# Reordered front-end trigonometry, a new timetable for the early second-layer products, and a pipelined final normalisation

A Trainium2 kernel in Tile, reviewed for correctness before it was run.

## The reference

~~~python
import numpy as np
import jax
import jax.numpy as jnp
def _softmax(x, axis=-1):
    return jax.nn.softmax(x, axis=axis)
def _gelu(x):
    return jax.nn.gelu(x, approximate=True)
def _silu(x):
    return jax.nn.silu(x)
def _sigmoid(x):
    return jax.nn.sigmoid(x)
def _layernorm(x, axis=-1, eps=1e-05):
    m = jnp.mean(x, axis=axis, keepdims=True)
    v = jnp.var(x, axis=axis, keepdims=True)
    return (x - m) / jnp.sqrt(v + eps)
def _scatter_add(tgt, idx, src, axis=0):
    return tgt.at[idx].add(src)
def _segment_sum(src, seg, n):
    return jax.ops.segment_sum(src, seg, n)
kernel_name = 'mk_gnn_resnorm_d1_gnn_r8_2b60a8'
def setup_inputs(seed: int=0):
    np.random.seed(seed)
    _w = jnp.asarray
    def _rec_inputs():
        import jax
        import jax.numpy as jnp
        _gk = jax.random.key(seed)
        x = -8.776e-05 + 1 * jax.random.normal(jax.random.fold_in(_gk, 1), (1250, 512), jnp.float32)
        src = jax.random.randint(jax.random.fold_in(_gk, 2), (40000,), 0, 1250, jnp.int32)
        dst = jax.random.randint(jax.random.fold_in(_gk, 3), (40000,), 0, 1250, jnp.int32)
        _o = jnp.argsort(dst, stable=True)
        src = src[_o]
        dst = dst[_o]
        edge_attr_3 = -0.000369394 + 0.57735 * jax.random.normal(jax.random.fold_in(_gk, 11), (40000, 3), jnp.float32)
        edge_weight = jax.random.uniform(jax.random.fold_in(_gk, 13), (40000,), jnp.float32, 0.0, 1.39999)
        return (x, src, dst, edge_attr_3, edge_weight)
    x, src, dst, edge_attr_3, edge_weight = _rec_inputs()
    def _L0_gnn_setup():
        import jax, jax.numpy as jnp
        import numpy as np
        N_NODES = 1250
        N_EDGES = 20000
        R_CUT = 1.4415
        N_RBF = 20
        def silu(x):
            return x * jax.nn.sigmoid(x)
        def _painn_block(x, edge_index, edge_attr1, edge_attr2, W1, b1, W2, b2, W3, b3, U, V, Wu1, bu1, Wu2, bu2):
            src, dst = (edge_index[0], edge_index[1])
            E = src.shape[0]
            x_j = x[src]
            v_j = x_j[:, :384].reshape(E, 128, 3)
            s_j = x_j[:, 384:]
            s_j = silu(s_j @ W1 + b1) @ W3 + b3
            r = edge_attr2[:, None]
            n = jnp.arange(1, N_RBF + 1, dtype=x.dtype)
            rbf = jnp.sqrt(2.0 / R_CUT) * jnp.sin(n * jnp.pi * r / R_CUT) / r
            cutoff = 0.5 * (jnp.cos(jnp.pi * r / R_CUT) + 1.0) * (r < R_CUT)
            edge_basis = rbf * cutoff @ W2 + b2
            split = s_j * edge_basis
            s1, s2, s3 = (split[:, :128], split[:, 128:256], split[:, 256:])
            v_msg = v_j * s1[:, :, None] + s3[:, :, None] * edge_attr1[:, None, :]
            msg = jnp.concatenate([v_msg.reshape(E, 384), s2], axis=1)
            x = x + jax.ops.segment_sum(msg, dst, num_segments=N_NODES)
            x_j = x[src]
            v = x_j[:, :384].reshape(E, 3, 128)
            v = v @ U
            v_V = v @ V
            v = v.reshape(E, 128, 3)
            v_V = v_V.reshape(E, 128, 3)
            norm = jnp.linalg.norm(v_V, axis=2)
            s = x_j[:, 384:]
            h = silu(jnp.concatenate([norm, s], axis=1) @ Wu1 + bu1) @ Wu2 + bu2
            s1, s2, s3 = (h[:, :128], h[:, 128:256], h[:, 256:])
            v = v * s1[:, :, None]
            dot = jnp.einsum('ijk,ijk->ij', v, v_V)
            scal = dot + s3
            msg = jnp.concatenate([v.reshape(E, 384), scal], axis=1)
            x = x + jax.ops.segment_sum(msg, dst, num_segments=N_NODES)
            return x
        key = jax.random.key(seed)
        ks = jax.random.split(key, 12)
        x = jax.random.normal(ks[0], (N_NODES, 512), jnp.float32)
        edge_index = jax.random.randint(ks[1], (2, N_EDGES), 0, N_NODES, dtype=jnp.int64)
        ea1 = jax.random.normal(ks[2], (N_EDGES, 3), jnp.float32)
        edge_attr1 = ea1 / jnp.linalg.norm(ea1, axis=1, keepdims=True)
        edge_attr2 = jax.random.uniform(ks[3], (N_EDGES,), jnp.float32) * 1.3 + 0.1
        def lin(k, fi, fo):
            return (jax.random.normal(k, (fi, fo), jnp.float32) / np.sqrt(fi)).astype(jnp.float32)
        return {'x': x, 'edge_index': edge_index, 'edge_attr1': edge_attr1, 'edge_attr2': edge_attr2, 'W1': lin(ks[4], 128, 128), 'b1': jnp.zeros(128, jnp.float32), 'W2': lin(ks[5], 20, 384), 'b2': jnp.zeros(384, jnp.float32), 'W3': lin(ks[6], 128, 384), 'b3': jnp.zeros(384, jnp.float32), 'U': lin(ks[7], 128, 128), 'V': lin(ks[8], 128, 128), 'Wu1': lin(ks[9], 256, 128), 'bu1': jnp.zeros(128, jnp.float32), 'Wu2': lin(ks[10], 128, 384), 'bu2': jnp.zeros(384, jnp.float32)}
    _L0_gnn_all = _L0_gnn_setup()
    _L0_gnn_in = {k: v for k, v in _L0_gnn_all.items() if k in ('W1', 'b1', 'W2', 'b2', 'W3', 'b3', 'U', 'V', 'Wu1', 'bu1', 'Wu2', 'bu2')}
    del _L0_gnn_all
    return {'x': x, 'src': src, 'dst': dst, 'edge_attr_3': edge_attr_3, 'edge_weight': edge_weight, 'L0_gnn_W1': _L0_gnn_in['W1'], 'L0_gnn_b1': _L0_gnn_in['b1'], 'L0_gnn_W2': _L0_gnn_in['W2'], 'L0_gnn_b2': _L0_gnn_in['b2'], 'L0_gnn_W3': _L0_gnn_in['W3'], 'L0_gnn_b3': _L0_gnn_in['b3'], 'L0_gnn_U': _L0_gnn_in['U'], 'L0_gnn_V': _L0_gnn_in['V'], 'L0_gnn_Wu1': _L0_gnn_in['Wu1'], 'L0_gnn_bu1': _L0_gnn_in['bu1'], 'L0_gnn_Wu2': _L0_gnn_in['Wu2'], 'L0_gnn_bu2': _L0_gnn_in['bu2']}
def reference(x, src, dst, edge_attr_3, edge_weight, L0_gnn_W1, L0_gnn_b1, L0_gnn_W2, L0_gnn_b2, L0_gnn_W3, L0_gnn_b3, L0_gnn_U, L0_gnn_V, L0_gnn_Wu1, L0_gnn_bu1, L0_gnn_Wu2, L0_gnn_bu2):
    import jax
    import jax.numpy as jnp
    def _L0_gnn_ref(x, edge_index, edge_attr1, edge_attr2, W1, b1, W2, b2, W3, b3, U, V, Wu1, bu1, Wu2, bu2):
        import jax, jax.numpy as jnp
        import numpy as np
        N_NODES = 1250
        N_EDGES = 20000
        R_CUT = 1.4415
        N_RBF = 20
        def silu(x):
            return x * jax.nn.sigmoid(x)
        def _painn_block(x, edge_index, edge_attr1, edge_attr2, W1, b1, W2, b2, W3, b3, U, V, Wu1, bu1, Wu2, bu2):
            src, dst = (edge_index[0], edge_index[1])
            E = src.shape[0]
            x_j = x[src]
            v_j = x_j[:, :384].reshape(E, 128, 3)
            s_j = x_j[:, 384:]
            s_j = silu(s_j @ W1 + b1) @ W3 + b3
            r = edge_attr2[:, None]
            n = jnp.arange(1, N_RBF + 1, dtype=x.dtype)
            rbf = jnp.sqrt(2.0 / R_CUT) * jnp.sin(n * jnp.pi * r / R_CUT) / r
            cutoff = 0.5 * (jnp.cos(jnp.pi * r / R_CUT) + 1.0) * (r < R_CUT)
            edge_basis = rbf * cutoff @ W2 + b2
            split = s_j * edge_basis
            s1, s2, s3 = (split[:, :128], split[:, 128:256], split[:, 256:])
            v_msg = v_j * s1[:, :, None] + s3[:, :, None] * edge_attr1[:, None, :]
            msg = jnp.concatenate([v_msg.reshape(E, 384), s2], axis=1)
            x = x + jax.ops.segment_sum(msg, dst, num_segments=N_NODES)
            x_j = x[src]
            v = x_j[:, :384].reshape(E, 3, 128)
            v = v @ U
            v_V = v @ V
            v = v.reshape(E, 128, 3)
            v_V = v_V.reshape(E, 128, 3)
            norm = jnp.linalg.norm(v_V, axis=2)
            s = x_j[:, 384:]
            h = silu(jnp.concatenate([norm, s], axis=1) @ Wu1 + bu1) @ Wu2 + bu2
            s1, s2, s3 = (h[:, :128], h[:, 128:256], h[:, 256:])
            v = v * s1[:, :, None]
            dot = jnp.einsum('ijk,ijk->ij', v, v_V)
            scal = dot + s3
            msg = jnp.concatenate([v.reshape(E, 384), scal], axis=1)
            x = x + jax.ops.segment_sum(msg, dst, num_segments=N_NODES)
            return x
        return _painn_block(x, edge_index, edge_attr1, edge_attr2, W1, b1, W2, b2, W3, b3, U, V, Wu1, bu1, Wu2, bu2)
    edge_index = jnp.stack([src, dst])
    x = _layernorm(x + _L0_gnn_ref(x, edge_index, edge_attr_3, edge_weight, L0_gnn_W1, L0_gnn_b1, L0_gnn_W2, L0_gnn_b2, L0_gnn_W3, L0_gnn_b3, L0_gnn_U, L0_gnn_V, L0_gnn_Wu1, L0_gnn_bu1, L0_gnn_Wu2, L0_gnn_bu2), axis=-1)
    return x
_drawn_inputs = setup_inputs
def setup_inputs(seed=0):
    import zlib
    import numpy as np
    out = dict(_drawn_inputs(seed))
    spreads = {'L0_gnn_b1': (0.0, 0.1),
     'L0_gnn_b2': (0.0, 0.347),
     'L0_gnn_b3': (0.0, 0.1),
     'L0_gnn_bu1': (0.0, 2.0),
     'L0_gnn_bu2': (0.0, 2.0)}
    factors = {}
    for name, (base, spread) in spreads.items():
        noise = np.random.default_rng([zlib.crc32(name.encode()), seed]).standard_normal(out[name].shape)
        drawn = base * np.exp(spread * noise) if base else spread * noise
        out[name] = jnp.asarray(drawn.astype(out[name].dtype))
    for name, factor in factors.items():
        out[name] = (out[name] * factor).astype(out[name].dtype)
    return out
~~~

## The kernel before

This version passed the check below.

Parts that the change does not touch are left out, as marked.

~~~python
import math
from contextlib import ExitStack
import numpy as np
import concourse.bass as bass
import concourse.tile as tile
from concourse import mybir
from concourse._compat import with_exitstack
F32 = mybir.dt.float32
F16 = mybir.dt.float16
BF16 = mybir.dt.bfloat16
F32R = mybir.dt.float32r
I32 = mybir.dt.int32
AF = mybir.ActivationFunctionType
ALU = mybir.AluOpType
AX = mybir.AxisListType
PSUM = bass.MemoryType.PSUM
P = 128
C = 128
V = 3 * C
R_CUT = 1.4415
N_RBF = 20
EPS = 1e-05
MAGIC = 12582912.0
TWO_PI = float(np.nextafter(np.float32(2.0 * math.pi), np.float32(0.0)))
NORM = 0.5 * math.sqrt(2.0 / R_CUT)
FEAT = 32
BIAS_ROWS = 33
CHUNK = 512
TPC = CHUNK // P
CPG = 4
SHARE = 16
MARGIN = 8
WIN = SHARE + 2 * MARGIN
GSPAN = CPG * SHARE
REACH = GSPAN - SHARE + WIN
KEPT = P - 2 * MARGIN
LOW = 256
PARTS = 5
PACK = 4096.0
REC = 8
GROUP = 4
LEAD = 3
LAG = 2
# ... lines 44 to 69 left out
):
# ... lines 71 to 73 left out
    NB = -(-n_nodes // P)
    tail = n_nodes - (NB - 1) * P
    NCH = -(-n_edges // CHUNK)
    NGR = -(-NCH // CPG)
    NCP = NGR * CPG
# ... lines 79 to 84 left out
    const = ctx.enter_context(tc.tile_pool(name="const", bufs=1))
    fields = ctx.enter_context(tc.tile_pool(name="fields", bufs=1))
    sh.counts = fields.tile([P, NB, NGR * GSPAN + REACH - GSPAN], F16, name="counts")
# ... lines 88 to 92 left out
    front = front_scope.enter_context(tc.tile_pool(name="front", bufs=1))
    ps_front = front_scope.enter_context(tc.tile_pool(name="ps_front", bufs=1, space=PSUM))
# ... lines 95 to 107 left out
    def numbers(shape, pattern, base, step, name):
        t = const.tile(shape, F32, name=name)
# ... lines 110 to 116 left out
    dst_r = front.tile([NCP, CHUNK], I32, name="dst_r")
    nc.gpsimd.memset(dst_r[unfilled:, :], inside)
    load_edges(dst_r, dst)
    sh.store = const.tile([P, NB * width * 3 // 2], F32, name="store")
    sh.xt = sh.store[:, : NB * width].rearrange("p (b f) -> p b f", f=width)
    last = n_nodes + MARGIN - (NB - 1) * P
    warm = const.tile([P, 1], F32, name="warm")
# ... lines 124 to 133 left out
    diff = front.tile([P, P], I32)
# ... lines 135 to 141 left out
    def load(engine, ap, shape, name):
        t = const.tile(shape, F32, name=name)
# ... lines 144 to 151 left out
    bias_f = front.tile([BIAS_ROWS, V + 2 * C], F32, name="bias_f")
# ... lines 153 to 164 left out
    w2_sb = const.tile([P, V], F32)
# ... lines 166 to 179 left out
    ident = const.tile([P, P], F32)
    nc.vector.tensor_scalar(ident, diff, 0.0, None, op0=ALU.is_equal)
    share = front.tile([NCP, 1], F32)
# ... lines 183 to 185 left out
    ones = const.tile([P, P], F32)
    nc.vector.memset(ones, 1.0)
    sh.ones_r = const.tile([BIAS_ROWS, P], F32R, name="ones_r")
# ... lines 189 to 191 left out
    row_i = front.tile([P, 1], I32)
    nc.vector.tensor_copy(row_i, part)
    nc.vector.tensor_scalar(row_i, row_i, -WIN, None, op0=ALU.bitwise_and)
    place = front.tile([P, 3], F32)
# ... lines 196 to 205 left out
    sh.sel = const.tile([P, 2, P], F32, name="sel")
    for k in range(2):
        nc.vector.tensor_scalar(sh.sel[:, k, :], lane, place[:, k : k + 1], None, op0=ALU.is_equal)
    local_r = front.tile([NCP, CHUNK], F32)
    nc.vector.tensor_scalar(local_r, dst_r, share, None, op0=ALU.subtract)
    ends = front.tile([NCP, 2], F32)
    nc.vector.tensor_reduce(ends[:, 0:1], local_r, AX.X, ALU.min)
    nc.vector.tensor_reduce(ends[:, 1:2], local_r, AX.X, ALU.max)
    misses = front.tile([NCP, 1], F32)
# ... lines 215 to 218 left out
    missed_i = fields.tile([1, 1], I32)
    missed = ps_front.tile([1, 1], F32)
    nc.tensor.matmul(missed, misses, ones[:NCP, 0:1], start=True, stop=True)
    nc.vector.tensor_copy(missed_i, missed)
    sh.local = fields.tile([P, NGR, TPC * CPG], F32, name="local")
    sh.weight = fields.tile([P, NGR, TPC * CPG], F32, name="weight")
    sh.attr = fields.tile([P, NGR, TPC * CPG, 3], F32, name="attr")
    sh.src_i = fields.tile([P, NGR, TPC * CPG], I32, name="src_i")
    sh.src_f = fields.tile([P, NGR, TPC * CPG], F32, name="src_f")
    def by_tile(ps, t, col, per, to):
        tp = ps.tile([P, TPC, P], F32, name="tp", bufs=2)
# ... lines 230 to 237 left out
    def turn_s(b0, n):
        tp = ps_front.tile([P, 4 * P], F32, name="xs", bufs=2)
        for b in range(n):
            nc.tensor.transpose(tp[:, b * P : (b + 1) * P], sh.xt[:, b0 + b, V:], ident)
        s_t = front.tile([C, 4 * P], F32, name="s_t", bufs=3)
        nc.vector.tensor_copy(s_t[:, : n * P], tp[:, : n * P])
        s_ts.append(s_t)
    def inner_layer(s_t, b0, n):
        hp = ps_front.tile([C, 4 * P], F32, name="hp", bufs=2)
# ... lines 247 to 259 left out
    sh.bias = const.tile([BIAS_ROWS, V + 2 * C], F32R, name="bias")
# ... lines 261 to 269 left out
    with in_windows.Else():
        general(tc, sh)
def places(sh, b):
    low = MARGIN if b == 0 else 0
    return low, min(P, sh.n_nodes + MARGIN - b * P), b * P - MARGIN + low
def by_sixteen(n):
    whole = n // 16 * 16
    return [(first, end) for first, end in ((0, whole), (whole, n)) if end > first]
# ... lines 278 to 288 left out
def turns(nc, rbf, r, half_n, n):
    ratio = rbf.tile([P, n], F32, name="ratio")
    nc.vector.tensor_scalar(ratio, r, 1.0 / R_CUT, 1.0, op0=ALU.mult, op1=ALU.min)
    turn = rbf.tile([P, n, N_RBF + 1], F32, name="turn")
# ... lines 293 to 298 left out
    whole = rbf.tile([P, n, N_RBF + 1], F32, name="whole")
# ... lines 300 to 302 left out
def waves(nc, rbf, turn, n):
    wave = rbf.tile([P, n, N_RBF + 1], F32, name="wave")
    nc.scalar.activation(wave, turn, AF.Sin, scale=TWO_PI)
    return wave
def damp(nc, rbf, r, wave, basis, n):
    inv = rbf.tile([P, n], F32, name="inv")
    nc.vector.reciprocal(inv, r)
    nc.vector.scalar_tensor_tensor(inv, r, R_CUT, inv, op0=ALU.is_lt, op1=ALU.mult)
    cut = rbf.tile([P, n], F32, name="cut")
# ... lines 312 to 318 left out
def second_table(tc, sh):
    nc = tc.nc
    NB, width, x1, ident = sh.NB, sh.width, sh.x1, sh.ident
    with tc.tile_pool(name="upd1", bufs=1) as one, tc.tile_pool(
        name="upd2", bufs=1
    ) as two, tc.tile_pool(name="ps_upd", bufs=1, space=PSUM) as ps_upd:
        vu = one.tile([P, NB, V], F32)
        vv = one.tile([P, NB, V], F32)
        s_t = one.tile([C, NB, P], F32)
        length = one.tile([P, NB, C], F32)
        for b in range(NB):
            tp = ps_upd.tile([P, 4, P], F32, name="tp", bufs=2)
            for i in range(4):
                nc.tensor.transpose(tp[:, i, :], x1[:, b, i * C : (i + 1) * C], ident)
            x_t = two.tile([P, 3, P], F32)
            nc.vector.tensor_copy(x_t, tp[:, :3, :])
            nc.scalar.copy(s_t[:, b, :], tp[:, 3, :])
            vu_p = ps_upd.tile([P, 3, C], F32)
            vut_p = ps_upd.tile([C, 3, P], F32)
# ... lines 338 to 344 left out
            vu_t = two.tile([C, 3, P], F32)
            nc.vector.tensor_copy(vu_t, vut_p)
            vv_p = ps_upd.tile([P, 3, C], F32)
# ... lines 348 to 351 left out
            square = two.tile([P, V], F32)
# ... lines 353 to 357 left out
        for b in range(NB):
            np_ = ps_upd.tile([P, P], F32, name="tp", bufs=2)
            nc.tensor.transpose(np_, length[:, b, :], ident)
            n_t = two.tile([C, P], F32)
            nc.vector.tensor_copy(n_t, np_)
            hp = ps_upd.tile([C, P], F32)
            nc.tensor.matmul(hp, sh.wu1_sb[:, 0, :], n_t, start=True, stop=False)
            nc.tensor.matmul(hp, sh.wu1_sb[:, 1, :], s_t[:, b, :], start=False, stop=True)
            h_t = two.tile([C, P], F32)
            nc.scalar.activation(h_t, hp, AF.Silu, bias=sh.bu1_sb)
            sp = ps_upd.tile([P, 2, C], F32)
# ... lines 369 to 372 left out
            s13 = two.tile([P, 2, C], F32)
            nc.vector.tensor_add(s13, sp, sh.bu2_sb)
            row = two.tile([P, width], F32)
# ... lines 376 to 380 left out
            prod = two.tile([P, V], F32)
            nc.vector.tensor_mul(prod, row[:, :V], vv[:, b, :])
            dot = two.tile([P, C], F32)
# ... lines 384 to 388 left out
def normalize(tc, sh, pool, row, y, low, high, node):
    nc = tc.nc
    stats = pool.tile([P, 6], F32, name="stats")
    nc.vector.bn_stats(stats, row)
    moments = pool.tile([P, 2], F32, name="moments")
    nc.vector.bn_aggr(moments, stats)
    scale = pool.tile([P, 1], F32, name="scale")
# ... lines 396 to 401 left out
    for i, j in by_sixteen(high - low):
        nc.sync.dma_start(sh.out[node + i : node + j, :], y[low + i : low + j, :])
def first_table(tc, sh):
    nc = tc.nc
    NB = sh.NB
    with tc.tile_pool(name="node1", bufs=1) as one, tc.tile_pool(
        name="node2", bufs=2
    ) as two, tc.tile_pool(name="ps_node", bufs=2, space=PSUM) as ps_node:
        s_t = one.tile([C, NB * P], F32)
        h_t = one.tile([C, NB * P], F32)
        for b0 in range(0, NB, 4):
            n = min(4, NB - b0)
            cols = slice(b0 * P, (b0 + n) * P)
            tp = ps_node.tile([P, 4 * P], F32)
# ... lines 416 to 418 left out
            hp = ps_node.tile([C, 4 * P], F32)
            nc.tensor.matmul(hp[:, : n * P], sh.w1_sb, s_t[:, cols], start=True, stop=True)
            nc.scalar.activation(h_t[:, cols], hp[:, : n * P], AF.Silu, bias=sh.b1_sb)
        for b in range(NB):
            pp = ps_node.tile([P, V], F32)
            nc.tensor.matmul(pp, sh.ones[0:1, :], sh.b3_sb, start=True, stop=False)
            nc.tensor.matmul(pp, h_t[:, b * P : (b + 1) * P], sh.w3_sb, start=False, stop=True)
            table_row(nc, sh, pp, b, two.tile([P, V + 2 * C], F32, name="row"))
def table_row(nc, sh, pp, b, row):
    nc.scalar.copy(row[:, V:], pp[:, C:])
    nc.vector.tensor_mul(
        row[:, :V].rearrange("p (k c) -> p k c", k=3),
        sh.xt[:, b, :V].rearrange("p (c k) -> p k c", k=3),
        pp[:, None, :C].to_broadcast([P, 3, C]),
    )
    nc.sync.dma_start(sh.table1[b * P : (b + 1) * P, :], row)
def windowed(tc, sh):
    nc = tc.nc
# ... lines 437 to 439 left out
    NP = NB * P
    BANK = 512
    EPG = TPC * CPG
    ROWS = 4
    assert NP == PARTS * LOW and P == 2 * GSPAN and WIN == 2 * SHARE and NGR == 2 * NB
    assert LOW == 2 * P and PARTS * REACH <= BANK and sh.n_nodes + MARGIN <= NP
    def lanes(g, i, j):
        c = g * CPG + j
        if c >= NCH:
            return 0
        n = CHUNK if c < NCH - 1 else last_rows
        return max(0, min(P, n - i * P))
    batches = [(g, i) for g in range(NGR) for i in range(TPC) if lanes(g, i, 0)]
    NT = len(batches)
    def tiles(g, i):
        return [j for j in range(CPG) if lanes(g, i, j)]
    def runs(g, i):
        out = []
        for j in tiles(g, i):
            if out and lanes(g, i, out[-1][-1]) == lanes(g, i, j):
                out[-1].append(j)
            else:
                out.append([j])
        return [(slice(js[0], js[-1] + 1), len(js), lanes(g, i, js[0])) for js in out]
    def group_rows(g):
        return max(j + 1 for j in range(CPG) if lanes(g, 0, j)) * WIN
# ... lines 466 to 475 left out
    with tc.tile_pool(name="msg", bufs=4) as pool, tc.tile_pool(
        name="rbf", bufs=1
    ) as rbf, tc.manual_schedule(), ExitStack() as banks:
        number = pool.tile([P, LOW], F16, name="number", bufs=1)
# ... lines 480 to 483 left out
        turn = pool.tile([P, 2, N_RBF, EPG], F32, name="turn", bufs=1)
        NE = NGR * EPG
        every = sh.weight.rearrange("p g t -> p (g t)")
        inv = pool.tile([P, V], F32, name="vv", bufs=1)[:, :NE]
        ratio = pool.tile([P, NE], F32, name="ratio", bufs=1)
        quarter = pool.tile([P, 1], F32, name="quarter", bufs=1)
        fade = pool.tile([P, NE], F32, name="fade", bufs=1)
        src_f = sh.src_f.rearrange("p g t -> p (g t)")
        low = pool.tile([P, NE], F32, name="low", bufs=1)
        worth, less = every, src_f
        magic = pool.tile([P, 2], F32, name="magic", bufs=1)
        column = pool.tile([P, NE, 2], F16, name="column", bufs=1)
        part = pool.tile([P, V], F32, name="square", bufs=1)[:, :NE]
        def ratios():
            nc.vector.tensor_scalar(ratio, every, 1.0 / R_CUT, 1.0, op0=ALU.mult, op1=ALU.min)
            nc.vector.memset(quarter, 0.25 * TWO_PI)
            nc.scalar.activation(fade, ratio, AF.Sin, bias=quarter, scale=-0.5 * TWO_PI)
        def fades(part):
            if part == 0:
                nc.vector.reciprocal(inv, every)
                return
            nc.vector.scalar_tensor_tensor(inv, every, R_CUT, inv, op0=ALU.is_lt, op1=ALU.mult)
            nc.vector.tensor_scalar(fade, fade, NORM, NORM, op0=ALU.mult, op1=ALU.add)
            nc.vector.tensor_mul(fade, fade, inv)
        def floors(to, size):
            nc.vector.tensor_scalar(
                to, src_f, 1.0 / size, -0.5 + 0.5 / size, op0=ALU.mult, op1=ALU.add
            )
            nc.vector.tensor_scalar(to, to, MAGIC, MAGIC, op0=ALU.add, op1=ALU.subtract)
        def split_sources(step):
            if step == 0:
                floors(part, LOW)
                nc.vector.scalar_tensor_tensor(
                    column, part[:, :, None].to_broadcast([P, NE, 2]), float(WIN),
                    sh.local.rearrange("p g t -> p (g t)")[:, :, None].to_broadcast([P, NE, 2]),
                    op0=ALU.mult, op1=ALU.add,
                )
                return
            floors(worth, P)
            nc.vector.scalar_tensor_tensor(
                low, worth, float(P), src_f, op0=ALU.mult, op1=ALU.subtract
            )
            nc.vector.scalar_tensor_tensor(
                worth, part, -2.0, worth, op0=ALU.mult, op1=ALU.add
            )
            nc.vector.tensor_scalar(worth, worth, PACK - 1.0, 1.0, op0=ALU.mult, op1=ALU.add)
            nc.vector.tensor_scalar(less, worth, -1.0, None, op0=ALU.mult)
            for k in range(2):
                nc.vector.memset(magic[:, k : k + 1], (MAGIC, -MAGIC)[k])
        sums = {1: pool.tile([P, width], F32, name="sums_1", bufs=2)}
        nc.gpsimd.memset(sums[1][P - WIN :, :], 0.0)
        def work():
            return ps_work.tile([P, BANK], F32, name="work")
        rows_of, msgs, onehots, turned, hots, spread = {}, {}, {}, {}, {}, {}
        aggs, adjs, ebs, pairs = {}, {}, {}, {}
        def gather(t):
            g, i = batches[t]
            rows_t = pool.tile([P, CPG, V + 2 * C], F32, name="rows_t", bufs=ROWS)
# ... lines 542 to 552 left out
        def make_turns(g, n, part):
            shape = [P, n, N_RBF, EPG]
            args = turn[:, :n].rearrange("p g n t -> p (g n t)")
            if part == 0:
                share = ratio[:, g * EPG : (g + n) * EPG].rearrange("p (g t) -> p g t", t=EPG)
                nc.vector.tensor_mul(
# ... lines 559 to 561 left out
            elif part == 1:
                wholes[g] = rbf.tile([P, 2 * N_RBF * EPG], F32, name="whole")[:, : n * N_RBF * EPG]
                nc.vector.tensor_scalar(
                    wholes[g], args, MAGIC, MAGIC, op0=ALU.add, op1=ALU.subtract
                )
            else:
                nc.vector.tensor_sub(args, args, wholes.pop(g))
                nc.scalar.activation(args, args, AF.Sin, scale=TWO_PI)
        wholes = {}
        basis = pool.tile([P, EPG, FEAT], F32, name="basis", bufs=1)
        nc.gpsimd.memset(basis[:, :, N_RBF:], 0.0)
        nc.gpsimd.memset(basis[:, :, N_RBF], 1.0)
        def make_basis(g):
            nc.vector.tensor_mul(
                basis[:, :, :N_RBF],
                turn[:, (g + 1) % 2 if g else 0].rearrange("p n t -> p t n"),
                fade[:, g * EPG : (g + 1) * EPG, None].to_broadcast([P, EPG, N_RBF]),
            )
        def turn_basis(g):
# ... lines 581 to 586 left out
            turned[g] = pool.tile([P, TPC, P], F32, name="basis_t", bufs=2)
            nc.scalar.copy(turned[g].rearrange("p i e -> p (i e)"), tp)
        def make_hot(g):
            hot = pool.tile([P, EPG, WIN], F32, name="hot", bufs=2)
# ... lines 591 to 597 left out
        def make_spread(g, half):
            if half == 0:
                spread[g] = pool.tile([P, EPG, 3, WIN], F32, name="spread", bufs=2)
# ... lines 601 to 607 left out
        def mark_sources(t):
            g, i = batches[t]
            one = pool.tile([P, CPG, P], F16, name="one", bufs=3)
            for j in tiles(g, i):
                e = g * EPG + i * CPG + j
                nc.scalar.activation(one[:, j, :], number[:, :P], AF.Abs, bias=low[:, e : e + 1])
            for j in tiles(g, i):
                e = g * EPG + i * CPG + j
                nc.scalar.activation(
                    one[:, j, :], one[:, j, :], AF.Relu,
                    scale=less[:, e : e + 1], bias=worth[:, e : e + 1],
                )
            onehots[t] = one
        def edge_factors(t):
            g, i = batches[t]
            eb = ps_work.tile([P, CPG, BANK], F32, name="eb")
# ... lines 624 to 630 left out
        def messages(t):
            g, i = batches[t]
            eb, rows_t = ebs.pop(t), rows_of.pop(t)
            msg = pool.tile([P, CPG, V + 2 * C], F32, name="msg", bufs=2)
            for js, n, m in runs(g, i):
# ... lines 636 to 642 left out
        def make_pair(t):
            g, i = batches[t]
            pair = pool.tile([P, CPG, PARTS * WIN], F16, name="pair", bufs=2)
# ... lines 646 to 657 left out
        def add_messages(t):
            g, i = batches[t]
            if i == 0:
                aggs[g] = ps_sum.tile([P, width], F32, name="agg")
            agg, msg, js = aggs[g], msgs.pop(t), tiles(g, i)
            for j in js:
                m = lanes(g, i, j)
# ... lines 665 to 677 left out
        def count_links(t):
            g, i = batches[t]
            if i == 0:
                adjs[g] = ps_sum.tile([P, BANK], F32, name="adj")
# ... lines 682 to 692 left out
        def close_group(g):
            agg, rows = aggs.pop(g), group_rows(g)
            if g % 2 == 0:
                assert rows == P
                sums[g] = pool.tile([P, width], F32, name="sums_0", bufs=1)
                nc.scalar.copy(sums[g], agg)
            else:
                if g + 2 < NGR:
                    assert rows == P
                    sums[g + 2] = pool.tile([P, width], F32, name="sums_1", bufs=2)
# ... lines 703 to 709 left out
            high = pool.tile([P, PARTS, REACH], F32, name="high", bufs=1)[:, :, : reach(g)]
            nc.scalar.activation(high, adj, AF.Identity, scale=1.0 / PACK, bias=magic[:, 0:1])
            both = pool.tile([P, 2, PARTS, REACH], F16, name="both", bufs=1)[:, :, :, : reach(g)]
# ... lines 713 to 741 left out
        def take_block(b):
            blk, xb = blks.pop(b), sh.xt[:, b, :]
            x1 = pool.tile([P, width], F32, name="x1", bufs=2)
# ... lines 745 to 754 left out
        def turn_nodes(b):
# ... lines 756 to 760 left out
            x_t = pool.tile([P, 4, P], F32, name="x_t", bufs=1)
            nc.scalar.copy(x_t.rearrange("p i n -> p (i n)"), tp)
            upd[b] = [x_t]
        def times_u(b):
# ... lines 765 to 770 left out
            vu = pool.tile([P, V], F32, name="vu", bufs=1)
            nc.scalar.copy(vu, vu_p[:, :V])
            upd[b].append(vu)
        def times_uv(b):
# ... lines 775 to 780 left out
            square = pool.tile([P, V], F32, name="square", bufs=1)
            nc.scalar.activation(square, vv_p[:, :V], AF.Square)
            vv = pool.tile([P, V], F32, name="vv", bufs=1)
# ... lines 784 to 795 left out
        def root(b):
            tp = upd[b].pop()
            n_t = pool.tile([C, P], F32, name="n_t", bufs=1)
# ... lines 799 to 806 left out
        def curve(b):
            vu, vv, hp = upd[b]
            h_t = pool.tile([C, P], F32, name="h_t", bufs=1)
            nc.scalar.activation(h_t, hp[:, :P], AF.Silu, bias=sh.bu1_sb)
            upd[b] = [vu, vv, h_t]
        def layer(out, h_t, h, stop):
            bias = sh.bias[:, V + h * C : V + (h + 1) * C]
            nc.tensor.matmul(out, sh.ones_r, bias, start=True, stop=False)
            nc.tensor.matmul(out, h_t, sh.wu2_sb[:, h, :], start=False, stop=stop)
        def factors(b):
# ... lines 817 to 819 left out
            s1 = pool.tile([P, C], F32, name="s1", bufs=1)
            nc.scalar.copy(s1, sp[:, :C])
            upd[b].append(s1)
        def scale_row(b):
            vu, vv, h_t, s1 = upd[b]
            row = x1s[b][:, :V]
            nc.vector.tensor_mul(
                row.rearrange("p (c k) -> p c k", k=3),
                vu.rearrange("p (c k) -> p c k", k=3),
                s1[:, :, None].to_broadcast([P, C, 3]),
            )
            prod = pool.tile([P, V], F32, name="square", bufs=1)
            nc.vector.tensor_mul(prod, row, vv)
            upd[b] = [h_t, prod]
        def end_row(b):
            h_t, prod = upd.pop(b)
            sp = work()
            layer(sp[:, :C], h_t, 1, False)
            over_parts(sp[:, :C], prod, False)
            nc.scalar.copy(x1s[b][:, V:], sp[:, :C])
        def part_row(b, k):
            if k < 2:
                nc.scalar.copy(table2(b, k), x1s[b])
            else:
                nc.vector.tensor_sub(table2(b, 2), x1s.pop(b), table2(b, 1))
        def less_part(b):
            nc.vector.tensor_sub(x1s[b], x1s[b], table2(b, 0))
        accs, rest, kept, held = {}, {}, {}, {}
        ACCS = 1 + 2 + CPG
        def accumulator(b):
            if b == ACCS + 1:
                return work()
            if b in (0, ACCS):
                return ps_sum.tile([P, width], F32, name="agg")
            if b in (1, ACCS + 2):
                return ps_sum.tile([P, BANK], F32, name="adj")
            if b == 2:
                return ps_sum.tile([P, BANK], F32, name="begun")
            if b == 3:
                held["eb"] = ps_work.tile([P, CPG, BANK], F32, name="eb")
            return held["eb"][:, b - 3, :]
        def five_rows(name, bufs):
            to = pool.tile([P, CPG, V + 2 * C], F32, name=name, bufs=bufs)
# ... lines 863 to 865 left out
        def load_x(first):
            n = min(5, NB - first)
            to = five_rows("rows_t", ROWS)
            if first == 0:
                nc.gpsimd.memset(to[:MARGIN, 0, :], 0.0)
            cols = slice(0, width)
            for b in range(first, first + n):
# ... lines 873 to 878 left out
        def load_rest(first):
# ... lines 880 to 882 left out
            for k in range(n):
                b = first + k
                rows = places(sh, b)[1]
                rest[b] = to[:, k, :]
                nc.gpsimd.tensor_add(rest[b][:rows], rest[b][:rows], kept.pop(b)[:rows])
                if b in partial:
                    nc.gpsimd.tensor_add(rest[b], rest[b], partial.pop(b))
        def products(acc, b, first, end, start, stop):
            for a in range(first, end):
                for k in range(3):
                    nc.tensor.matmul(
                        acc, counts[:, a, b * P : (b + 1) * P], table2(a, k),
                        start=(start and a == first and k == 0),
                        stop=(stop and a == end - 1 and k == 2),
                    )
        begun, partial = {}, {}
        def begin_out(b, a, last, kept):
            if a == 0:
                accs[b] = ps_sum.tile([P, BANK], F32, name="begun")
            products(accs[b], b, a, a + 1, a == 0, last and not kept)
            if last and not kept:
                partial[b] = pool.tile([P, width], F32, name=f"begun_{b}", bufs=1)
                nc.scalar.copy(partial[b], accs.pop(b))
        def add_out(b, first, end):
            new = b not in accs
            if new:
                accs[b] = accumulator(b)
            products(accs[b], b, first, end, new, end == NB)
        def end_out(b):
            row = rest.pop(b)
            nc.vector.tensor_add(row, row, accs.pop(b))
            normalize(tc, sh, pool, row, row, *places(sh, b))
        last_step = {}
        for t, (g, _) in enumerate(batches):
            last_step[g] = t
        first, early, late, dve = {}, {}, {}, {}
        def at(when, step, fn, *args):
            when.setdefault(step, []).append((fn, args))
        def pair_turns(g, part, t):
            n = min(2, NGR - g)
            if n > 0:
                at(dve, t, make_turns, g, n, part)
        for k in range(3):
            pair_turns(1, k, 0)
        for g in range(NGR):
            at(early, last_step[g] + 1, close_group, g)
            at(dve, last_step[g] + 1, add_counts, g)
        for t, (g, i) in enumerate(batches):
            if t + 1 < NT:
                at(early, t, mark_sources, t + 1)
            if g + 1 < NGR:
                if g % 2:
                    if i == 0:
                        at(dve, t, make_hot, g + 1)
                        at(early, t, turn_basis, g + 1)
                    elif i == 1:
                        at(dve, t, make_spread, g + 1, 0)
                        pair_turns(g + 2, 0, t)
                    elif i == 2:
                        at(dve, t, make_spread, g + 1, 1)
                else:
                    if i == 1:
                        at(dve, t, make_hot, g + 1)
                    elif i == 2:
                        at(dve, t, make_basis, g + 1)
                        at(dve, t, make_spread, g + 1, 0)
                    elif i == 3:
                        at(first, t, turn_basis, g + 1)
                        at(dve, t, make_spread, g + 1, 1)
                        if g + 2 < NGR:
                            at(dve, t, make_basis, g + 2)
        begin, begins, ends = 0, [], {}
        for b in range(NB):
            begin = max(last_step[2 * b + 1] + 1, begin + 8)
            at(late, begin, sum_block, b)
            at(dve, begin + 1, take_block, b)
            at(dve, begin + 2, keep_rest, b)
            at(early, begin + 2, turn_nodes, b)
            at(early, begin + 3, times_u, b)
            at(late, begin + 3, times_uv, b)
            at(late, begin + 4, lengths, b)
            at(first, begin + 5, root, b)
            at(early, begin + 5, hidden, b)
            at(first, begin + 6, curve, b)
            at(early, begin + 6, factors, b)
            at(dve, begin + 7, scale_row, b)
            at(first, begin + 8, end_row, b)
            begins.append(begin)
            ends[b] = end = begin + 8
            steps = (1, 4, 5, 6) if end < NT else (0, 0, 0, 0)
            for when, step, fn, *args in (
                (first, steps[0], part_row, b, 0), (dve, steps[1], less_part, b),
                (late, steps[2], part_row, b, 1), (dve, steps[3], part_row, b, 2),
            ):
                at(when if end < NT else dve, end + step, fn, *args)
        for g in range(3, NGR, 2):
            pair_turns(g, 1, last_step[g - 2])
            pair_turns(g, 2, last_step[g - 2] + 1)
        for c, b in zip(range(3, NB), (0, 1, 3, 4, 5, 6, 2)):
            n = begun[b] = c - 1
            for a in range(n):
                t = begins[c - 1] + (a * (CPG + 3) // (n - 1))
                at(early, t, begin_out, b, a, a == n - 1, c == NB - 1)
        free = last_step[NGR - 1] + 2
        for first_b in range(0, NB, 5):
            at(dve, free, load_x, first_b)
            at(dve, free + 1 if first_b + 5 < NB else ends[NB - 1] - 5, load_rest, first_b)
        old = NB - 1
        units = [(b, a) for a in range(old) for b in range(ACCS) if a >= begun.get(b, 0)]
        spare = [(when, step) for step in range(free, ends[NB - 1] + 1) for when in (first, early, late)]
        for n, (b, a) in enumerate(units):
            when, step = spare[n * len(spare) // len(units)]
            at(when, step, add_out, b, a, a + 1)
        def run(when, step):
            for fn, args in when.get(step, []):
                fn(*args)
        att_r, src_r, wgt_r = sh.att_r, sh.src_r, sh.wgt_r
        def turn_weights():
            sh.by_tile(ps_rows, wgt_r, 0, 1, sh.weight)
        def turn_sources():
            nc.vector.tensor_scalar(src_r, src_r.bitcast(I32), float(MARGIN), None, op0=ALU.add)
            sh.by_tile(ps_rows, src_r, 0, 1, sh.src_f)
            nc.vector.tensor_copy(sh.src_i, sh.src_f)
        def turn_attr(k):
            sh.by_tile(ps_rows, att_r, k, 3, sh.attr[:, :, :, k])
        uv_sb = pool.tile([C, C], F32, name="uv", bufs=1)
        with tc.tile_pool(name="ps_rows", bufs=1, space=PSUM) as ps_rows:
            turns_of = lambda: [make_turns(0, 1, k) for k in range(3)]
            beside = {
                1: (turn_weights, ratios), 2: (turns_of,), 3: (turn_sources,),
                4: (lambda: turn_attr(0),), 5: (lambda: turn_attr(1), lambda: fades(0)),
                6: (lambda: turn_attr(2),),
            }
            for b in range(NB):
                if b % 4 == 0:
                    name, bufs = (("rows_t", ROWS), ("msg", 2), ("msg", 2))[b // 4]
                    row = pool.tile([P, CPG, V + 2 * C], F32, name=name, bufs=bufs)
                pp = ps_rows.tile([P, BANK], F32, name="pp", bufs=4)[:, :V]
                nc.tensor.matmul(pp, sh.ones_r, sh.bias[:, :V], start=True, stop=False)
                nc.tensor.matmul(
                    pp, sh.h_t[:, b * P : (b + 1) * P], sh.w3_sb, start=False, stop=True
                )
                table_row(nc, sh, pp, b, row[:, b % 4, :])
                for fn in beside.get(b, ()):
                    fn()
            fades(1)
            make_basis(0)
            make_hot(0)
            split_sources(0)
# ... lines 1032 to 1034 left out
            ut_p = ps_rows.tile([C, C], F32, name="ut")
            nc.tensor.transpose(ut_p, sh.u_sb, ident)
            ut = pool.tile([C, P], F32, name="n_t", bufs=1)
            nc.scalar.copy(ut, ut_p)
            uv_p = ps_rows.tile([C, C], F32, name="uv_p")
            nc.tensor.matmul(uv_p, ut, sh.v_sb, start=True, stop=True)
            nc.scalar.copy(uv_sb, uv_p)
        ps_work = banks.enter_context(tc.tile_pool(name="ps_work", bufs=1, space=PSUM))
        ps_sum = banks.enter_context(tc.tile_pool(name="ps_sum", bufs=1, space=PSUM))
# ... lines 1044 to 1048 left out
        edge_factors(0)
        for t in range(max(*early, *late, *dve) + 1):
            if t + ahead < NT:
                gather(t + ahead)
# ... lines 1053 to 1057 left out
            if 1 <= t <= NT:
                add_messages(t - 1)
                count_links(t - 1)
            run(early, t)
            if t + 1 < NT:
                edge_factors(t + 1)
            run(late, t)
            run(dve, t)
        for b in range(ACCS):
            add_out(b, old, NB)
        assert NB == ACCS + 3
        add_out(ACCS + 1, begun.get(ACCS + 1, 0), NB)
        end_out(0)
        add_out(ACCS, begun.get(ACCS, 0), NB)
        end_out(1)
        add_out(ACCS + 2, begun.get(ACCS + 2, 0), NB)
        for b in (*range(2, ACCS), ACCS + 1, ACCS, ACCS + 2):
            end_out(b)
def general(tc, sh):
    with ExitStack() as ctx:
        _general(ctx, tc, sh)
def _general(ctx, tc, sh):
# ... lines 1080 to 1086 left out
    nc.scalar.dma_start(sh.xt[: sh.tail, NB - 1, :], sh.x[(NB - 1) * P :, :])
    nc.sync.dma_start(sh.b3_sb, sh.b3.rearrange("(o f) -> o f", o=1))
    first_table(tc, sh)
    EP = max(p for p in range(1, P + 1) if n_edges % p == 0)
    EJ = n_edges // EP
    NG = n_edges // (GROUP * P) + NB
    NT = NG * GROUP
    edges = ctx.enter_context(tc.tile_pool(name="edges", bufs=1))
    sh.bu2_sb = edges.tile([P, 2, C], F32, name="bu2_sb")
    for h, first in ((0, 0), (1, 2 * C)):
        part_of = bass.AP(tensor=sh.bu2.tensor, offset=sh.bu2.offset + first, ap=[[0, P], [1, C]])
        nc.sync.dma_start(sh.bu2_sb[:, h, :], part_of)
    x1 = sh.x1 = sh.xt
    xt = edges.tile([P, NB, width], F32)
# ... lines 1101 to 1106 left out
    sort_pool = sort_scope.enter_context(tc.tile_pool(name="sort", bufs=1))
    dst_i = sort_pool.tile([EP, EJ], I32)
    nc.sync.dma_start(dst_i, sh.dst.rearrange("(p j) -> p j", p=EP))
    src_e = sort_pool.tile([EP, EJ], I32)
    nc.sync.dma_start(src_e, sh.src.rearrange("(p j) -> p j", p=EP))
    attr_e = sort_pool.tile([EP, EJ, 3], F32)
    nc.sync.dma_start(attr_e, sh.edge_attr.rearrange("(p j) k -> p j k", p=EP))
    assert EJ <= sh.NGR * TPC * CPG
    weight_e = sh.weight.rearrange("p g t -> p (g t)")[:EP, :EJ]
    nc.sync.dma_start(weight_e, sh.edge_weight.rearrange("(p j) -> p j", p=EP))
    before = edges.tile([P, P], F32)
    diff = sort_pool.tile([P, P], I32)
    nc.gpsimd.iota(diff, pattern=[[1, P]], base=0, channel_multiplier=-1)
    nc.vector.tensor_scalar(before, diff, 0.0, None, op0=ALU.is_gt)
    ones = sort_pool.tile([P, EJ], F32)
    nc.vector.memset(ones, 1.0)
    group_no = edges.tile([P, NG], F32)
# ... lines 1124 to 1127 left out
    zeros = edges.tile([P, width], F32)
# ... lines 1129 to 1132 left out
    slots = edges.tile([P, NT, REC], F32)
    nc.gpsimd.memset(slots, 0.0)
    nc.gpsimd.memset(slots[:, :, 3], 1.0)
    nc.gpsimd.memset(slots[:, :, 4], -1.0)
    nc.sync.dma_start(records.rearrange("(p t) f -> p t f", t=NT), slots)
    blk_i = sort_pool.tile([EP, EJ], I32)
    nc.vector.tensor_scalar(blk_i, dst_i, 7, None, op0=ALU.logical_shift_right)
    low_i = sort_pool.tile([EP, EJ], I32)
    nc.vector.tensor_scalar(low_i, dst_i, P - 1, None, op0=ALU.bitwise_and)
    rec_e = sort_pool.tile([EP, EJ, REC], F32)
# ... lines 1143 to 1147 left out
    mine = sort_pool.tile([EP, NB, EJ], F32)
    upto = sort_pool.tile([EP, NB, EJ], F32)
    for b in range(NB):
        nc.vector.tensor_scalar(mine[:, b, :], blk_i, float(b), None, op0=ALU.is_equal)
        nc.vector.tensor_tensor_scan(
            upto[:, b, :], ones[:EP, :EJ], mine[:, b, :], 0.0, op0=ALU.mult, op1=ALU.add
        )
    total = sort_pool.tile([EP, NB], F32)
    nc.vector.tensor_copy(total, upto[:, :, EJ - 1])
    start = edges.tile([P, NB], F32)
    end = edges.tile([P, NB], F32)
    first = sort_pool.tile([EP, NB], F32)
    with tc.tile_pool(name="ps_sort", bufs=1, space=PSUM) as ps_sort:
        rows_before = ps_sort.tile([EP, NB], F32)
        nc.tensor.matmul(rows_before, before[:EP, :EP], total, start=True, stop=True)
        count = ps_sort.tile([P, NB], F32)
        nc.tensor.matmul(count, ones[:EP, :P], total, start=True, stop=True)
        groups_i = edges.tile([P, NB], I32)
        nc.vector.tensor_scalar(groups_i, count, float(GROUP * P - 1), None, op0=ALU.add)
        nc.vector.tensor_scalar(
            groups_i, groups_i, (GROUP * P).bit_length() - 1, None, op0=ALU.logical_shift_right
        )
        groups = edges.tile([P, NB], F32)
        nc.vector.tensor_scalar(groups, groups_i, 1.0, None, op0=ALU.max)
        nc.vector.tensor_tensor_scan(end, ones[:, :NB], groups, 0.0, op0=ALU.mult, op1=ALU.add)
        nc.vector.tensor_sub(start, end, groups)
        nc.vector.tensor_scalar(
# ... lines 1175 to 1182 left out
    slot = sort_pool.tile([EP, EJ], F32)
    nc.vector.tensor_reduce(slot, upto.rearrange("p b j -> p j b"), AX.X, ALU.add)
    slot_i = sort_pool.tile([EP, EJ], I32)
    nc.vector.tensor_copy(slot_i, slot)
    tile_i = sort_pool.tile([EP, EJ], I32)
    nc.vector.tensor_scalar(tile_i, slot_i, 7, None, op0=ALU.logical_shift_right)
    lane_i = sort_pool.tile([EP, EJ], I32)
    nc.vector.tensor_scalar(lane_i, slot_i, P - 1, None, op0=ALU.bitwise_and)
    row_i = sort_pool.tile([EP, EJ], I32)
# ... lines 1192 to 1203 left out
    keep = edges.tile([P, NG], F32)
# ... lines 1205 to 1209 left out
    last_f = edges.tile([P, NB], F32)
    nc.vector.tensor_scalar(last_f, end, -1.0, float(P), op0=ALU.add, op1=ALU.mult)
    last_i = edges.tile([P, NB], I32)
# ... lines 1213 to 1216 left out
    for st in scatters:
        tc.add_manual_dep(got.ins, st.ins.name, sync, reason="it reads all edges' records")
    src_i = edges.tile([P, NT], I32)
    nc.vector.tensor_copy(src_i, slots[:, :, 5])
    basis = edges.tile([P, NT, FEAT], F32)
    nc.gpsimd.memset(basis[:, :, N_RBF:], 0.0)
    nc.gpsimd.memset(basis[:, :, N_RBF], 1.0)
    NQ = 8
    TQ = NT // NQ
    with tc.tile_pool(name="rbf", bufs=2) as rbf:
# ... lines 1227 to 1230 left out
    def edge_sums(table, sums, begin, finish, add, pool, ps_agg):
# ... lines 1232 to 1234 left out
        def close_group(g):
            total_g = pool.tile([P, width], F32, name="total_g", bufs=4)
# ... lines 1237 to 1241 left out
        for step in range(NT + LAG):
            t = step
            if t < NT:
                rows_t = pool.tile([P, wide], F32, name="rows_t", bufs=6)
# ... lines 1246 to 1252 left out
                hots[t] = pool.tile([P, P], F32, name="hot", bufs=4)
                nc.vector.tensor_scalar(hots[t], lane, slots[:, t, 4:5], None, op0=ALU.is_equal)
            t = step - LAG
            if t >= 0:
                g, i = divmod(t, GROUP)
                if i == 0:
                    aggs[g] = ps_agg.tile([P, width], F32, name="agg")
# ... lines 1260 to 1265 left out
        for b in range(NB):
            block = pool.tile([P, width], F32, name="block", bufs=4)
# ... lines 1268 to 1274 left out
    with tc.tile_pool(name="msg", bufs=4) as pool, tc.tile_pool(
        name="ps_agg", bufs=2, space=PSUM
    ) as ps_agg, tc.tile_pool(name="ps_eb", bufs=4, space=PSUM) as ps_eb, tc.tile_pool(
        name="ps_bt", bufs=2, space=PSUM
    ) as ps_bt, tc.manual_schedule():
        basis_t, ebs, msgs = {}, {}, {}
        def turn_basis(g):
            tp = ps_bt.tile([P, P], F32, name="tp")
# ... lines 1283 to 1285 left out
            basis_t[g] = pool.tile([P, P], F32, name="basis_t")
            nc.scalar.copy(basis_t[g], tp)
        def edge_factors(t):
# ... lines 1289 to 1291 left out
            ebs[t] = ps_eb.tile([P, V], F32, name="eb")
# ... lines 1293 to 1296 left out
        def begin1(t, rows_t):
# ... lines 1298 to 1300 left out
            msg = pool.tile([P, V + 2 * C], F32, name="msg")
            nc.vector.tensor_mul(msg[:, V:], rows_t[:, V:], eb[:, C:])
            along = pool.tile([P, V], F32, name="along")
# ... lines 1304 to 1330 left out
    with tc.tile_pool(name="fin", bufs=3) as pool, tc.tile_pool(
        name="ps_fin", bufs=2, space=PSUM
    ) as ps_agg:
        nc.vector.tensor_add(xt, xt, x1)
        def add2(b, block):
            nc.vector.tensor_add(x1[:, b, :], xt[:, b, :], block)
            n = P if b < NB - 1 else sh.tail
            y = pool.tile([P, width], F32, name="y")
# ... lines 1339 to 1342 left out
_INS = [
# ... lines 1344 to 1347 left out
_OUTS = [((1250, 512), "float32")]
def kernel(**inputs):
# ... lines 1350 to 1353 left out
    for name in _INS:
        a = np.ascontiguousarray(inputs[name])
        arrays[f"in_{name}_dram"] = a
        args.append(
            nc.dram_tensor(
# ... lines 1359 to 1361 left out
    for i, (shape, dtype) in enumerate(_OUTS):
        args.append(
            nc.dram_tensor(
# ... lines 1365 to 1372 left out
~~~

## The change

The version shortens the start and the tail of the windowed path. The sine work for the first group and the cutoff is moved behind the table rows, so that the scalar engine evaluates its sines together. The partial second-layer sums are spread differently over the idle steps: block 0 is left to the end, block 7 is begun early, and blocks 4 and 5 share one interval. At the end, normalisation is split into `end_out` and `norm_out`, two blocks apart, with the final scaling moved to the scalar engine as one Identity activation.

~~~diff
--- before.py
+++ after.py
@@ -496,8 +496,9 @@
         part = pool.tile([P, V], F32, name="square", bufs=1)[:, :NE]
         def ratios():
             nc.vector.tensor_scalar(ratio, every, 1.0 / R_CUT, 1.0, op0=ALU.mult, op1=ALU.min)
             nc.vector.memset(quarter, 0.25 * TWO_PI)
+        def cosines():
             nc.scalar.activation(fade, ratio, AF.Sin, bias=quarter, scale=-0.5 * TWO_PI)
         def fades(part):
             if part == 0:
                 nc.vector.reciprocal(inv, every)
@@ -563,10 +564,11 @@
                 wholes[g] = rbf.tile([P, 2 * N_RBF * EPG], F32, name="whole")[:, : n * N_RBF * EPG]
                 nc.vector.tensor_scalar(
                     wholes[g], args, MAGIC, MAGIC, op0=ALU.add, op1=ALU.subtract
                 )
-            else:
+            elif part == 2:
                 nc.vector.tensor_sub(args, args, wholes.pop(g))
+            if part == 3 or part == 2 and g > 0:
                 nc.scalar.activation(args, args, AF.Sin, scale=TWO_PI)
         wholes = {}
         basis = pool.tile([P, EPG, FEAT], F32, name="basis", bufs=1)
         nc.gpsimd.memset(basis[:, :, N_RBF:], 0.0)
@@ -907,12 +909,30 @@
             new = b not in accs
             if new:
                 accs[b] = accumulator(b)
             products(accs[b], b, first, end, new, end == NB)
+        ending = {}
         def end_out(b):
             row = rest.pop(b)
             nc.vector.tensor_add(row, row, accs.pop(b))
-            normalize(tc, sh, pool, row, row, *places(sh, b))
+            stats = pool.tile([P, 6], F32, name="stats")
+            nc.vector.bn_stats(stats, row)
+            moments = pool.tile([P, 2], F32, name="moments")
+            nc.vector.bn_aggr(moments, stats)
+            scale = pool.tile([P, 2], F32, name="scale")
+            nc.vector.tensor_scalar(scale[:, 0:1], moments[:, 1:2], EPS, None, op0=ALU.add)
+            nc.scalar.activation(scale[:, 0:1], scale[:, 0:1], AF.Sqrt)
+            ending[b] = row, moments, scale
+        def norm_out(b):
+            row, moments, scale = ending.pop(b)
+            nc.vector.reciprocal(scale[:, 0:1], scale[:, 0:1])
+            nc.vector.tensor_scalar(
+                scale[:, 1:2], moments[:, 0:1], scale[:, 0:1], -1.0, op0=ALU.mult, op1=ALU.mult
+            )
+            nc.scalar.activation(row, row, AF.Identity, scale=scale[:, 0:1], bias=scale[:, 1:2])
+            low, high, node = places(sh, b)
+            for i, j in by_sixteen(high - low):
+                nc.sync.dma_start(sh.out[node + i : node + j, :], row[low + i : low + j, :])
         last_step = {}
         for t, (g, _) in enumerate(batches):
             last_step[g] = t
         first, early, late, dve = {}, {}, {}, {}
@@ -977,13 +997,15 @@
                 at(when if end < NT else dve, end + step, fn, *args)
         for g in range(3, NGR, 2):
             pair_turns(g, 1, last_step[g - 2])
             pair_turns(g, 2, last_step[g - 2] + 1)
-        for c, b in zip(range(3, NB), (0, 1, 3, 4, 5, 6, 2)):
-            n = begun[b] = c - 1
-            for a in range(n):
-                t = begins[c - 1] + (a * (CPG + 3) // (n - 1))
-                at(early, t, begin_out, b, a, a == n - 1, c == NB - 1)
+        for c, of in zip(range(4, NB), ((1,), (3,), (4, 5), (6,), (7,), (2,))):
+            for k, b in enumerate(of):
+                n = begun[b] = c - 1 if k == len(of) - 1 else c - 2
+                begin, long = begins[c - 1] + 4 * k, 8 // len(of)
+                for a in range(n):
+                    t = begin + a * (long - 1) // (n - 1)
+                    at(early, t, begin_out, b, a, a == n - 1, c == NB - 1)
         free = last_step[NGR - 1] + 2
         for first_b in range(0, NB, 5):
             at(dve, free, load_x, first_b)
             at(dve, free + 1 if first_b + 5 < NB else ends[NB - 1] - 5, load_rest, first_b)
@@ -998,21 +1020,22 @@
                 fn(*args)
         att_r, src_r, wgt_r = sh.att_r, sh.src_r, sh.wgt_r
         def turn_weights():
             sh.by_tile(ps_rows, wgt_r, 0, 1, sh.weight)
+        def number_sources():
+            nc.vector.tensor_scalar(src_r, src_r.bitcast(I32), float(MARGIN), None, op0=ALU.add)
         def turn_sources():
-            nc.vector.tensor_scalar(src_r, src_r.bitcast(I32), float(MARGIN), None, op0=ALU.add)
             sh.by_tile(ps_rows, src_r, 0, 1, sh.src_f)
             nc.vector.tensor_copy(sh.src_i, sh.src_f)
         def turn_attr(k):
             sh.by_tile(ps_rows, att_r, k, 3, sh.attr[:, :, :, k])
         uv_sb = pool.tile([C, C], F32, name="uv", bufs=1)
         with tc.tile_pool(name="ps_rows", bufs=1, space=PSUM) as ps_rows:
-            turns_of = lambda: [make_turns(0, 1, k) for k in range(3)]
             beside = {
-                1: (turn_weights, ratios), 2: (turns_of,), 3: (turn_sources,),
-                4: (lambda: turn_attr(0),), 5: (lambda: turn_attr(1), lambda: fades(0)),
-                6: (lambda: turn_attr(2),),
+                0: (turn_weights, number_sources), 2: (turn_sources, ratios),
+                4: (lambda: turn_attr(0), lambda: make_turns(0, 1, 0)),
+                5: (lambda: turn_attr(1), lambda: make_turns(0, 1, 1)),
+                6: (lambda: turn_attr(2), lambda: make_turns(0, 1, 2)),
             }
             for b in range(NB):
                 if b % 4 == 0:
                     name, bufs = (("rows_t", ROWS), ("msg", 2), ("msg", 2))[b // 4]
@@ -1024,8 +1047,11 @@
                 )
                 table_row(nc, sh, pp, b, row[:, b % 4, :])
                 for fn in beside.get(b, ()):
                     fn()
+            cosines()
+            make_turns(0, 1, 3)
+            fades(0)
             fades(1)
             make_basis(0)
             make_hot(0)
             split_sources(0)
@@ -1070,10 +1096,14 @@
         end_out(0)
         add_out(ACCS, begun.get(ACCS, 0), NB)
         end_out(1)
         add_out(ACCS + 2, begun.get(ACCS + 2, 0), NB)
-        for b in (*range(2, ACCS), ACCS + 1, ACCS, ACCS + 2):
-            end_out(b)
+        order = (*range(ACCS), ACCS + 1, ACCS, ACCS + 2)
+        for k in range(2, NB):
+            norm_out(order[k - 2])
+            end_out(order[k])
+        norm_out(order[-2])
+        norm_out(order[-1])
 def general(tc, sh):
     with ExitStack() as ctx:
         _general(ctx, tc, sh)
 def _general(ctx, tc, sh):
~~~

## The check

The check is the build for the chip, then a run in the instruction-level simulator with its race detector on. The run must end, and the outputs must be finite and agree with the reference within bounds. The ways it can end:

A. it passes
B. a data race: two accesses to the same memory (SBUF, PSUM or DRAM) that nothing orders, a PSUM bank conflict among them
C. a semaphore race: a wait that different increments can meet, or an increment or clear that is not ordered with a wait and can change what the wait sees
D. deadlock or hang: instructions wait on each other for ever, whether the build finds the cycle, the simulator stops, or the run times out
E. NaN or inf turns up in an output or on the way
F. wrong values: finite, but they differ from the reference by more than the check allows
G. a read of memory that was never written or still holds another tile's data, or an access out of bounds
H. the build refuses the kernel: no space, an operand or instruction that the hardware rules do not allow, or a check of the builder such as low-precision accumulation
I. the chip stops the program with an error

## The review, before the run

Sizes: NB = 10, NGR = 20, NT = 80, `last_step[g]` = 4g+3, `begins[b]` = 8b+8, `ends[b]` = 8b+16.

**Front end: safe.**
- `turn_weights` runs at b=0, `ratios` at b=2, and `make_turns(0, 1, 0)` at b=4, so `ratio` exists before it is used.
- For g=0, part 2 pops `wholes` and part 3 applies Sin. For g>0, part 2 does both.
- `cosines` precedes `fades(1)`, and `make_basis(0)` follows both. `split_sources`, which overwrites `every`, still comes later.
- `number_sources` shifts `src_r` once, before `turn_sources`.

**Final normalisation: safe.**
- At most two blocks are pending in `ending`, while `stats`, `moments` and `scale` take the pool's four buffers.
- The bias is mean·rstd·(-1), so the Identity activation gives (row-mean)·rstd.
- The loop over `order`, with the calls before and after it, calls `end_out` and `norm_out` once per block.
- `end_out(0)` releases "agg" before block 7 takes it. `end_out(1)` releases "adj" before block 9 takes it.

**PSUM and SBUF slots: safe.**
- The banks are work 1, eb 4, agg 1, adj 1 and begun 1, eight in all.
- "begun" passes from one block to the next: block 4 ends at step 51 and block 5 starts at 52; block 5 ends at 55 and block 6 starts at 56.
- There are still six `begun_{b}` tiles.
- In `units`, block 3 comes before blocks 4 to 6, so `held["eb"]` exists when they need it.
- Each quadrant of a bank holds one accumulation group at a time.

**`table2(a, k)` readiness: safe.** Its last part is emitted at dve step 8a+22 for a up to 7. The tightest reads are a=2 at 39 (ready 38), a=3 at 47 (46), a=4 at 55 (54), a=5 at 63 (62), a=6 at 71 (70) and a=7 at 79 (78).

**`counts` readiness: this deserves the least trust.** `begin_out(b, a)` multiplies by `counts[:, a, b * P : (b + 1) * P]`. Group g covers columns 64g to 64g+79 (the last group fewer), so block b is complete only after `add_counts(2b+1)`.

That call is placed by `at(dve, last_step[g] + 1, add_counts, g)`, which is dve step 8b+8. Within a step the loop runs `run(early, t)` before `run(dve, t)`.

| block | c | first `begin_out` (early) | `add_counts(2b+1)` (dve) |
|---|---|---|---|
| 1 | 4 | 32 | 16 |
| 3 | 5 | 40 | 32 |
| 4 | 6 | 48 | 40 |
| 5 | 6 | 52 | 48 |
| 6 | 7 | 56 | **56** |
| 7 | 8 | 64 | **64** |
| 2 | 9 | 72 | 24 |

The old list gave block 6 to c=8, at step 64, one full interval after its counts. Now `begin_out(6, 0, ...)` is emitted at early 56 and `add_counts(13)` at dve 56. Likewise `begin_out(7, 0, ...)` at early 64 precedes `add_counts(15)`.

Tile derives dependencies from program order. It therefore keeps the read ahead of the write as a write-after-read: no race is reported, and the matmul uses old counts.

The product for a=0 is never repeated: `begun[6]` = 6 and `begun[7]` = 7, so `add_out` starts beyond it. The products for a≥1 run in later steps and see complete counts.

The loss is all links from source block 0 that group 13 (columns 832 to 895 of block 6) and group 15 (columns 960 to 1023 of block 7) contribute. Source block 0 holds 120 of 1250 nodes, so a node with about 32 incoming edges loses about 3. About 128 of the 1250 output rows lose second-layer messages, far beyond rounding.

The kind of failure depends on what the unfinished columns hold. `both` is a separate fp16 tile covering the whole reach, and neighbouring groups overlap by 16 columns. Both facts suggest adding into a zeroed `counts`, though the initialisation is not shown. With zeros the result is finite and wrong. Without them, columns 848 to 895 of block 6 would be unwritten, giving a refused read or NaN.

Chances: A 7%, B 2%, C 1%, D 2%, E 6%, F 74%, G 6%, H 2%, I 0%.

Forecast: F

## The result

The version read memory that it had not written, or went out of bounds.

~~~text
RuntimeError: Attempt to read data for sbuf tensor counts_61 (id: 6) accessed memory that's partially uninitialized
~~~

## The repair

A later version passed the same check. Against the failing version:

~~~diff
--- before.py
+++ after.py
@@ -992,19 +992,19 @@
             steps = (1, 4, 5, 6) if end < NT else (0, 0, 0, 0)
             for when, step, fn, *args in (
                 (first, steps[0], part_row, b, 0), (dve, steps[1], less_part, b),
                 (late, steps[2], part_row, b, 1), (dve, steps[3], part_row, b, 2),
             ):
                 at(when if end < NT else dve, end + step, fn, *args)
         for g in range(3, NGR, 2):
             pair_turns(g, 1, last_step[g - 2])
             pair_turns(g, 2, last_step[g - 2] + 1)
-        for c, of in zip(range(4, NB), ((1,), (3,), (4, 5), (6,), (7,), (2,))):
+        for c, of in zip(range(4, NB), ((1,), (3,), (0, 4), (5,), (6,), (2,))):
             for k, b in enumerate(of):
                 n = begun[b] = c - 1 if k == len(of) - 1 else c - 2
                 begin, long = begins[c - 1] + 4 * k, 8 // len(of)
                 for a in range(n):
                     t = begin + a * (long - 1) // (n - 1)
                     at(early, t, begin_out, b, a, a == n - 1, c == NB - 1)
         free = last_step[NGR - 1] + 2
         for first_b in range(0, NB, 5):
             at(dve, free, load_x, first_b)
~~~

## Why

The fault is in the new timetable:

`for c, of in zip(range(4, NB), ((1,), (3,), (4, 5), (6,), (7,), (2,))):`

With `begin, long = begins[c - 1] + 4 * k, 8 // len(of)` it decides when each block's early products start. They read `counts[:, a, b * P : (b + 1) * P]`, so every column of block b must be written by then.

The columns are filled group by group. GSPAN is 64 and REACH is 80, so group g spans columns 64g to 64g+79 (the last group fewer), and block b is complete only after group 2b+1. The line `at(dve, last_step[g] + 1, add_counts, g)` sets the time. With 40000 edges there are 20 groups of 4 batches, so `last_step[g]` is 4g+3. `add_counts(2b+1)` therefore sits in the dve list of step 8b+8. Also `begins[b]` is 8b+8.

Block 6 has c = 7, so it begins at `begins[6]` = 56. `add_counts(13)` is in step 56 as well. The main loop calls `run(early, t)` before `run(dve, t)`, and `begin_out` is in `early`. The product for a = 0 is thus emitted before the counts of group 13.

It reads columns 768 to 895. Group 12 reaches only to 847, so columns 848 to 895 belong to group 13 alone and hold no counts yet. That is a read over a partly written range, as the tool says: "accessed memory that's partially uninitialized". Block 7 repeats the fault at step 64 with `add_counts(15)`. The products for a ≥ 1 fall in later steps and are safe.

The earlier version's list, `(0, 1, 3, 4, 5, 6, 2)` from c = 3, started every block at step 8b+16 or later. Block 6, for example, began at 64, eight steps after its last counts.

The repair changes only the tuple, to `((1,), (3,), (0, 4), (5,), (6,), (2,))`. Start steps against the step of the last counts:

| block | starts | last `add_counts` |
|---|---|---|
| 0 | 48 | 8 |
| 4 | 52 | 40 |
| 5 | 56 | 48 |
| 6 | 64 | 56 |

Blocks 1, 3 and 2 are unchanged. Block 7 is no longer begun early. `begun.get(ACCS, 0)` then gives 0, and all its products run at the end. This cures the order. Nothing is cleared to please the checker, and the products read finished counts.

The moved sines, `number_sources`, the new `end_out` and `norm_out`, and the final loop over `order` have nothing to do with the message. They stay in the version that passed.

Not settled: the body of `add_counts` is among the lines left out. The refusal shows that the columns are not initialised in advance, but not how they are first written. The message names the tensor and no instruction. Block 6's first product is the earliest offender in code order.

## On a chip

Yes, by the code: the a = 0 product would multiply with whatever bytes lay in those columns, and it is never recomputed, since `begun[6]` is 6 and `begun[7]` is 7. Unless those bytes happened to equal the missing counts, the rows concerned would be wrong or not finite; what SBUF would hold there on a chip is not shown.

## The review in hindsight

The review found the cause exactly: its table sets `begin_out(6, 0, ...)` at early 56 against `add_counts(13)` at dve 56, and the same for block 7 at 64. It then chose F where the result is G.

The step that went wrong is "Both facts suggest adding into a zeroed `counts`, though the initialisation is not shown." The separate `both` tile and the 16-column overlap are equally compatible with adding only in the overlap and writing the other 64 columns for the first time. The old timetable did not help either: each block started after its last counts, so that version would pass with or without a zeroed tile.

The lines that would decide this are left out, so the choice could not be checked by reading. The review did state the other branch correctly: "columns 848 to 895 of block 6 would be unwritten, giving a refused read or NaN". Given that, 74% for F against 6% for G was far too lopsided. An unknown initialisation called for a much more even split.

## What to carry to other kernels

When a timetable of early work is reshuffled, recompute for each moved consumer the step at which its last input is produced, and compare that with its new start. If both land in the same step, the order of emission inside the step decides. A reader emitted before its writer gets old or unwritten bytes, and dependencies tracked in program order do not repair that. Which symptom follows depends on whether the buffer was initialised, so find its first write before naming one.
